# A change to a kernel

A Trainium2 kernel in raw Bass. Each change is traced through the code before it is run; then its result is given, and at the end why.

## The inputs

The reference program's inputs, by name, type and shape:

~~~text
L0_attn_x: float32 [2, 1024, 128]
L0_attn_W_qkv: float32 [384, 128]
L0_attn_W_out: float32 [128, 128]
L0_ffn_W1: float32 [8, 128, 512]
L0_ffn_b1: float32 [8, 512]
L0_ffn_W2: float32 [8, 512, 128]
L0_ffn_b2: float32 [8, 128]
L0_c: float32 [2, 128]
L0_wmod: float32 [128, 768]
~~~

## The kernel

This version passes the check below. Parts that the changes do not touch are left out, as marked.

~~~python
from contextlib import ExitStack
import concourse.bass as bass
from concourse import mybir
F32 = mybir.dt.float32
F16 = mybir.dt.float16
I32 = mybir.dt.int32
ALU = mybir.AluOpType
ACT = mybir.ActivationFunctionType
AX = mybir.AxisListType
P = 128
B, L, E = 2, 1024, 128
HEADS = 16
D = E // HEADS
CHUNK = 32
HALF = 4
HALVES = L // (P * HALF)
STEPS = B * HALVES
TILES = B * L // P
CPT = P // CHUNK
CPH = HALF * CPT
HG = P // CHUNK
GROUPS = HEADS // HG
GW = HG * D + HG
NUM = HG * D
OW = GROUPS * GW
EXPERTS = 8
FF = 512
FC = FF // P
SLOTS = TILES + EXPERTS - 1
PLACES = TILES
NO_PLACE = EXPERTS * PLACES
LN_EPS = 1e-5
SCALE = float(D) ** -0.5
RSQRT_SEED = float(0x5F3759DF)
W = HALF * P
SPREAD = 32.0
def build(nc, x_d, wqkv_d, wout_d, w1_d, b1_d, w2_d, b2_d, c_d, wmod_d, out_d):
    rows_d = nc.dram_tensor("rows_x1_h2", (B * L, 2 * E), F32, kind="Internal").ap()
    with ExitStack() as ctx:
        def sb(name, shape, dtype=F32):
            return ctx.enter_context(nc.sbuf_tensor(name, [P, *shape], dtype))
        def sem(name):
            return ctx.enter_context(nc.semaphore(name))
        ps = ctx.enter_context(nc.psum_tensor("ps", [P, 8, 512], F32))
# ... lines 45 to 58 left out
        row_mod = sb("row_mod", [B, 4, E])
        gates = sb("gates", [B, 2, E])
        row_cb1 = sb("row_cb1", [B, E])
        w1 = sb("w1", [EXPERTS + 1, FF])
        w2 = sb("w2", [EXPERTS + 1, FC, E])
        b1_rows = sb("b1_rows", [P])
        b1 = sb("b1", [(EXPERTS + 1) * FC])
        b2_pair = sb("b2_pair", [EXPERTS, E])
        ident = sb("ident", [P])
        before = sb("before", [P], F16)
# ... lines 69 to 80 left out
        den_mask = sb("den_mask", [HG])
        def two(name, shape, dtype=F32):
            return [sb(f"{name}{h}", shape, dtype) for h in range(2)]
        def one(name, shape, dtype=F32):
            return [sb(name, shape, dtype)] * 2
# ... lines 86 to 93 left out
        rs_b = sb("rs_b", [TILES])
        xn = two("xn", [HALF, E])
        part_a = sb("part_a", [5 * W + CPH * HG * CHUNK])
        h_t, e_q, e_k, k_t, e_kt_rows = [[part_a[:, k * W:(k + 1) * W]] * 2 for k in range(5)]
# ... lines 98 to 102 left out
        q_t = [arena[:, h * W:(h + 1) * W] for h in range(2)]
        q_hi = two("q_hi", [W], F16)
        q_lo = two("q_lo", [W], F16)
        k_hi = one("k_hi", [W], F16)
        k_lo = one("k_lo", [W], F16)
        kx_all = sb("kx_all", [2, 2, CPH, HG, CHUNK], F16)
        kx_hi = [kx_all[:, 0, h, :, :, :] for h in range(2)]
        kx_lo = [kx_all[:, 1, h, :, :, :] for h in range(2)]
        k_tok = two("k_tok", [HALF, P])
        v_tok = two("v_tok", [HALF, GROUPS, GW])
        vx = [arena[:, 2 * W + h * CPH * OW:2 * W + (h + 1) * CPH * OW]
              .rearrange("p (c g n) -> p c g n", c=CPH, g=GROUPS) for h in range(2)]
# ... lines 115 to 117 left out
        b2 = part[0][:, :, :, :].rearrange("p t c o -> p (t c o)")[:, 0:(EXPERTS + 1) * E] \
            .rearrange("p (e d) -> p e d", d=E)
        state = two("state", [HALF + 1, OW])
        den = two("den", [HEADS])
        rden = two("rden", [HEADS])
        heads_out = one("heads_out", [HALF, E])
        a_t = one("a_t", [W])
# ... lines 125 to 128 left out
        gate_sgn = a_t[0][:, :].rearrange("p (b k e) -> p b k e", b=B, k=2)
        rt_s = two("rt_s", [2 * HALF])
        rt_t = two("rt_t", [2 * HALF])
        rt_i = two("rt_i", [2 * HALF], I32)
        rt_f = two("rt_f", [2 * HALF])
        rt_m = two("rt_m", [2 * HALF])
        rt_g = sb("rt_g", [TILES])
        rt_r = two("rt_r", [2 * HALF])
        rt_k = two("rt_k", [2 * HALF])
        rt_i2 = sb("rt_i2", [2 * HALF], I32)
        rt_i3 = sb("rt_i3", [2 * HALF], I32)
        onehot = sb("onehot", [TILES, EXPERTS], F16)
        earlier = sb("earlier", [STEPS - 1, EXPERTS], F16)
        rank_sb = sb("rank_sb", [HALF, EXPERTS])
        rank8 = two("rank8", [2 * HALF, EXPERTS])
        oh_place = two("oh_place", [2 * HALF, P], F16)
        oh_token = two("oh_token", [2 * HALF, P], F16)
        table = sb("table", [P])
        table16 = sb("table16", [P], F16)
        total = sb("total", [EXPERTS])
        tot_i = sb("tot_i", [EXPERTS], I32)
        tiles_of = sb("tiles_of", [EXPERTS])
        ends = two("ends", [EXPERTS])
        passed = sb("passed", [SLOTS, EXPERTS])
        weighed = sb("weighed", [SLOTS, EXPERTS])
        slot_g = sb("slot_g", [SLOTS])
        slot_b = sb("slot_b", [SLOTS])
        slot_c = sb("slot_c", [SLOTS])
        slot_gi = sb("slot_gi", [SLOTS], I32)
        slot_gm = sb("slot_gm", [SLOTS], I32)
        pick = sb("pick", [SLOTS], F16)
        tok_f = sb("tok_f", [SLOTS])
        tok_e = sb("tok_e", [SLOTS])
        src_f = sb("src_f", [SLOTS])
        src_i = sb("src_i", [SLOTS], I32)
        dst_f = sb("dst_f", [SLOTS])
        dst_i = sb("dst_i", [SLOTS], I32)
        second = sb("second", [SLOTS])
        first = sb("first", [SLOTS])
        got = arena[:, :].rearrange("p (n a e) -> p n a e", n=SLOTS, a=2)
        h_row = two("h_row", [E])
        h_hi = two("h_hi", [P], F16)
        h_lo = two("h_lo", [P], F16)
        w1_now = [flat[:, k * 2 * FF:(k + 1) * 2 * FF].bitcast(F16).rearrange("p (x a f) -> p x a f", x=2, a=2)
                  for k in range(2)]
        hid = [part[0][:, :, :, :].rearrange("p t c o -> p (t c o)")[:, k * 2 * FF:(k + 1) * 2 * FF]
               .rearrange("p (x c t) -> p x c t", x=2, c=FC) for k in range(2)]
        b2_now = kx_all[:, :, :, :, :, :].rearrange("p a h c k m -> p (a h c k m)").bitcast(F32)[:, 0:SLOTS * E] \
            .rearrange("p (n e) -> p n e", n=SLOTS)
        b1_now = sb("b1_now", [SLOTS, 2 * FC])
        y_b = sb("y_b", [E])
        gate_a = sb("gate_a", [E])
        gate_b = sb("gate_b", [E])
        y_g = sb("y_g", [E])
        done = got[:, :, 0, :]
        in_small = sem("in_small")
        in_x0 = sem("in_x0")
        in_x = sem("in_x")
        in_w1 = sem("in_w1")
        in_w2 = sem("in_w2")
        in_b2 = sem("in_b2")
        const = sem("const")
        masks = sem("masks")
        setup_pe = sem("setup_pe")
        setup_act = sem("setup_act")
        setup_dve = sem("setup_dve")
        dve_cols = sem("dve_cols")
        dve_gates = sem("dve_gates")
        dve_stats = sem("dve_stats")
        b2_ready = sem("b2_ready")
        dve_xn = sem("dve_xn")
        pool_xn = sem("pool_xn")
        pe_xT = sem("pe_xT")
        pe_q = sem("pe_q")
        pe_k = sem("pe_k")
        pe_vT = sem("pe_vT")
        pe_kv = sem("pe_kv")
        pe_vx = sem("pe_vx")
        pe_qk = sem("pe_qk")
        pe_ds = sem("pe_ds")
        pe_o = sem("pe_o")
# ... lines 210 to 231 left out
        dve_sm = sem("dve_sm")
        dve_st = sem("dve_st")
        dve_ao = sem("dve_ao")
        dve_x1 = sem("dve_x1")
        dve_h2 = sem("dve_h2")
        dve_perm = sem("dve_perm")
        pool_oh = sem("pool_oh")
        pool_v = sem("pool_v")
        dve_oh = sem("dve_oh")
        dve_v = sem("dve_v")
        dve_run = sem("dve_run")
        pe_total = sem("pe_total")
        dve_pick = sem("dve_pick")
        pe_slots = sem("pe_slots")
        dve_slots = sem("dve_slots")
        rows_out = sem("rows_out")
        gathered_even = sem("gathered_even")
        gathered_odd = sem("gathered_odd")
        gathered = (gathered_even, gathered_odd)
        act_row = sem("act_row")
        pe_hT = sem("pe_hT")
        act_hT = sem("act_hT")
        act_w1hi = sem("act_w1hi")
        pool_w1lo = sem("pool_w1lo")
        act_bias = sem("act_bias")
        dve_w1 = sem("dve_w1")
        dve_hlo = sem("dve_hlo")
        pe_w1 = sem("pe_w1")
        act_hid = sem("act_hid")
        dve_hid = sem("dve_hid")
        pe_y2 = sem("pe_y2")
        y_free = sem("y_free")
        dve_done = sem("dve_done")
        scattered = sem("scattered")
        turns = sem("turns")
        def wait_alone(eng, semaphore, value):
            eng.wait_ge(semaphore, value)
            eng.sem_inc(turns, 1)
        TURNS = range(-1, STEPS + 1)
        def parts_of(u):
            return u + 1 < STEPS, 0 <= u < STEPS, u > 0
        def banks_of(s):
            return (3, 2, 0, 1, 5) if s == 0 else (3, 2, 3, 2, 3)
        block = ctx.enter_context(nc.Block())
        @block.sync
        def _(sp):
            with nc.allow_non_contiguous_dma(reason="rows of experts"):
                sp.dma_start(x_all[:, 0:HALF, :], x_d[0:W, :].rearrange("(t p) e -> p t e", p=P)).then_inc(in_x0, 16)
                sp.dma_start(c_rows[0:B, :], c_d).then_inc(in_small, 16)
                sp.dma_start(wqkv[:, :, :], wqkv_d.rearrange("(g o) e -> o g e", o=P)).then_inc(in_small, 16)
                sp.dma_start(wmod[:, :], wmod_d).then_inc(in_small, 16)
                sp.dma_start(wout[:, :], wout_d).then_inc(in_small, 16)
                sp.dma_start(b1_rows[0:EXPERTS * FC, :], b1_d.rearrange("e (c p) -> (e c) p", p=P)).then_inc(in_small, 16)
                sp.dma_start(x_all[:, HALF:, :], x_d[W:, :].rearrange("(t p) e -> p t e", p=P)).then_inc(in_x, 16)
                sp.dma_start(b2[:, 0:EXPERTS, :], b2_d.rearrange("e d -> (e d)").partition_broadcast(P)
                             .rearrange("p (e d) -> p e d", d=E)).then_inc(in_b2, 16)
                sp.dma_start(b2[:, EXPERTS, :], b2_d[0, :].partition_broadcast(P)).then_inc(in_b2, 16)
                w1_v = w1_d.rearrange("e d f -> d e f")
                w2_v = w2_d.rearrange("e (c p) d -> p e c d", p=P)
                for e in range(EXPERTS):
                    sp.dma_start(w1[:, e, :], w1_v[:, e, :]).then_inc(in_w1, 16)
                    sp.dma_start(w2[:, e, :, :], w2_v[:, e, :, :]).then_inc(in_w2, 16)
                sp.dma_start(w1[:, EXPERTS, :], w1_v[:, 0, :]).then_inc(in_w1, 16)
                sp.dma_start(w2[:, EXPERTS, :, :], w2_v[:, 0, :, :]).then_inc(in_w2, 16)
                for s in range(STEPS):
                    sp.wait_ge(dve_h2, s + 1)
                    if s:
                        sp.wait_ge(rows_out, 16 * s)
                    sp.dma_start(rows_d[s * W:(s + 1) * W, :].rearrange("(t p) c -> p t c", p=P),
                                 rows[s % 2][:, :, :, :].rearrange("p t a e -> p t (a e)")).then_inc(rows_out, 16)
                sp.wait_ge(rows_out, 16 * STEPS)
        @block.gpsimd
        def _(pool):
# ... lines 305 to 332 left out
            def floor(y, f, i, m):
                g.tensor_copy(i, y)
                pool.drain()
                g.tensor_copy(f, i)
                pool.drain()
                g.tensor_tensor(m, f, y, ALU.subtract)
                pool.drain()
                g.tensor_scalar(m, m, 0.0, None, ALU.is_gt)
                pool.drain()
                g.tensor_tensor(f, f, m, ALU.subtract)
                pool.drain()
            def rest(x, f, divisor, out, m):
                g.tensor_scalar(m, f, -float(divisor), None, ALU.mult)
                pool.drain()
                g.tensor_tensor(out, x, m, ALU.add)
                pool.drain()
            def expert_of(c):
# ... lines 350 to 370 left out
                for j in range(HALF):
                    last = g.tensor_tensor(earlier[:, c + 1, :], earlier[:, c if j == 0 else c + 1, :],
                                           onehot[:, c * HALF + j, :], ALU.add)
                    if j < HALF - 1:
# ... lines 375 to 400 left out
            def norm_x(s):
                if s >= 2:
                    pool.wait_ge(pe_xT, s - 1)
                for j in range(HALF):
                    t = s * HALF + j
                    last = g.tensor_scalar(xn[s % 2][:, j, :], x_all[:, t, :], mean_var[:, t, 0:1], rstd[:, t:t + 1],
                                           ALU.subtract, ALU.mult)
                last.then_inc(pool_xn, 1)
# ... lines 409 to 428 left out
            def gather(n):
                if n >= 2:
                    pool.wait_ge(gathered[n % 2], 16 * (n // 2))
                g.indirect_dma_start(out=got[:, n, :, :].rearrange("p a e -> p (a e)"), out_offset=None,
                                     in_=rows_d, in_offset=bass.IndirectOffsetOnAxis(ap=src_i[:, n:n + 1], axis=0)
                                     ).then_inc(gathered[n % 2], 16)
            ahead = 4
            for n in range(ahead):
                gather(n)
            for n in range(SLOTS):
                if n + ahead < SLOTS:
                    gather(n + ahead)
                pool.wait_ge(dve_done, n + 1)
                g.indirect_dma_start(out=out_d, out_offset=bass.IndirectOffsetOnAxis(ap=dst_i[:, n:n + 1], axis=0),
                                     in_=done[:, n, :], in_offset=None, bounds_check=B * L - 1, oob_is_err=False
                                     ).then_inc(scattered, 16)
            pool.wait_ge(scattered, 16 * SLOTS)
        @block.scalar
        def _(act):
            a = nc.scalar
            act.wait_ge(setup_pe, 1)
            a.activation(silu_tmp[:, :], ps[:, 0, 0:B], ACT.Exp, scale=-1.0)
            a.activation(c_t[:, :], ps[:, 0, 0:B], ACT.Copy).then_inc(setup_act, 1)
            a.activation(w_t[:, :], ps[:, 1, 0:3 * E], ACT.Copy)
            a.activation(wo_t[:, :], ps[:, 2, 0:E], ACT.Copy)
            a.activation(b1[:, 0:EXPERTS * FC], ps[:, 3, 0:EXPERTS * FC], ACT.Copy, scale=SPREAD ** 2)
            a.activation(b1[:, EXPERTS * FC:], ps[:, 3, 0:FC], ACT.Copy, scale=SPREAD ** 2).then_inc(setup_act, 1)
            act.wait_ge(dve_cols, 1)
            def spread_values(s, f):
                act.wait_ge(pe_vx, s * CPT + f + 1)
                a.activation(vx[s % 2][:, 4 * f:4 * f + 4, :, 0:NUM].rearrange("p c g n -> p (c g) n"),
                             ps[:, 2 + f % 2, :].rearrange("p (c n) -> p c n", n=NUM), ACT.Copy).then_inc(act_vx, 1)
            def high_parts(s):
                act.wait_ge(dve_q, s + 1)
                a.activation(q_hi[s % 2][:, :], q_t[s % 2][:, :], ACT.Copy, scale=SPREAD).then_inc(act_qhi, 1)
                act.wait_ge(dve_k, s + 1)
                a.activation(k_hi[s % 2][:, :], k_t[s % 2][:, :], ACT.Copy, scale=SPREAD).then_inc(act_khi, 1)
            for u in TURNS:
                has_a, has_b, has_c = parts_of(u)
                s, h, b = u + 1, (u + 1) % 2, (u + 1) // HALVES
                c = u - 1
                if has_c and has_b:
                    act.wait_ge(pe_aT, c + 1)
                    if c == 0:
                        act.wait_ge(dve_gates, 1)
                    a.activation(a_t[0][:, :], ps[:, 6, :], ACT.Copy).then_inc(act_aT, 1)
                elif has_c:
                    for n in range(2):
                        act.wait_ge(pe_aT, c + 1 + n)
                        a.activation(a_t[0][:, n * 2 * P:(n + 1) * 2 * P], ps[:, 2 - 2 * n, 0:2 * P],
                                     ACT.Copy).then_inc(act_aT, 1)
                if has_a:
                    act.wait_ge(pe_xT, s + 1)
                    bank_q, bank_k, bank_v, *bank_kv = banks_of(s)
                    a.activation(h_t[h][:, :], ps[:, 2, :], ACT.Identity, scale=col_ca1[:, b:b + 1],
                                 bias=col_sa[:, b:b + 1]).then_inc(act_h, 1)
                    act.wait_ge(pe_q, s + 1)
                    if s:
                        act.wait_ge(dve_q, s)
                    a.activation(e_q[h][:, :], ps[:, bank_q, :], ACT.Exp)
                    a.activation(q_t[h][:, :], ps[:, bank_q, :], ACT.Relu).then_inc(act_eq, 1)
                    act.wait_ge(pe_k, s + 1)
                    if s:
                        act.wait_ge(dve_klo, s)
                    a.activation(e_k[h][:, :], ps[:, bank_k, :], ACT.Exp)
                    a.activation(k_t[h][:, :], ps[:, bank_k, :], ACT.Relu).then_inc(act_ek, 1)
                    if s == 0:
                        high_parts(s)
                    act.wait_ge(pe_vT, s + 1)
                    if s == 0:
                        act.wait_ge(masks, 1)
                    else:
                        act.wait_ge(pe_vx, s * CPT)
                    for k in range(HG):
                        last = a.activation(vx_t[h][:, :, k, :], ps[:, bank_v, :].rearrange("p (c m) -> p c m", m=CHUNK),
                                            ACT.Copy, scale=head_mask[:, k:k + 1])
                    last.then_inc(act_vTx, 1)
                    if s:
                        high_parts(s)
                    for n in range(2):
# ... lines 509 to 513 left out
                        a.activation(e_kt[h][:, two_tiles, :], kv[:, :, 0:P], ACT.Exp)
                        a.activation(k_tok[h][:, two_tiles, :], kv[:, :, 0:P], ACT.Relu)
                        for t in range(2):
                            last = a.activation(v_tok[h][:, 2 * n + t, :, 0:NUM],
                                                kv[:, t, P:].rearrange("p (g c) -> p g c", g=GROUPS), ACT.Copy)
                        last.then_inc(act_vt, 1)
                if u == 3:
                    act.wait_ge(in_w1, 16 * (EXPERTS + 1))
                    act.wait_ge(dve_kt, 2 * STEPS)
                    a.activation(w1_parts[:, :, 0, :], w1[:, :, :], ACT.Copy, scale=SPREAD).then_inc(act_w1hi, 1)
                if u >= 2 and u - 2 < STEPS - 2:
                    act.wait_ge(pe_rank, u - 1)
                    if u > 2:
                        act.wait_ge(pool_v, u - 2)
                    a.activation(rank_sb[:, :, :].rearrange("p t e -> p (t e)"), ps[:, 6, 0:HALF * EXPERTS],
                                 ACT.Copy).then_inc(act_rank, 1)
                if has_a:
                    spread_values(s, 0)
                    spread_values(s, 1)
                    if s:
                        act.wait_ge(dve_klo, s + 1)
                        for k in range(HG):
                            last = a.activation(kx_lo[h][:, :, k, :],
                                                k_lo[h][:, :].rearrange("p (c m) -> p c m", m=CHUNK),
                                                ACT.Copy, scale=head_mask[:, k:k + 1])
                        last.then_inc(act_kx, 1)
                    spread_values(s, 2)
                    spread_values(s, 3)
            def stage_biases(n):
                expert = act.value_load(slot_gm[0:1, bass.ds(n, 1)], min_val=0, max_val=EXPERTS - 1)
                a.activation(b1_now[:, bass.ds(n, 1), :].rearrange("p a c -> p (a c)"),
                             b1[:, bass.ds(expert * FC, 2 * FC)], ACT.Copy)
                a.activation(b2_now[:, bass.ds(n, 1), :].rearrange("p a e -> p (a e)"),
                             b2_pair[:, bass.ds(expert, 1), :].rearrange("p a e -> p (a e)"), ACT.Copy).then_inc(act_bias, 1)
            def row(n, k):
                a.activation(h_row[k][:, :], got[:, bass.ds(n, 1), 1, :].rearrange("p a e -> p (a e)"),
                             ACT.Copy).then_inc(act_row, 1)
            def column(k):
                a.activation(h_hi[k][:, :], ps[:, 6 + k, 0:P], ACT.Copy, scale=SPREAD).then_inc(act_hT, 1)
            def relu_first(n, k):
                for c in range(FC):
                    last = a.activation(hid[k][:, 0, c, :], ps[:, 2 * k, c * P:(c + 1) * P], ACT.Relu,
                                        bias=b1_now[:, bass.ds(n, 1), c])
                last.then_inc(act_hid, 1)
            act.wait_ge(dve_slots, 1)
            act.wait_ge(b2_ready, 1)
            stage_biases(0)
            for n in range(2):
                act.wait_ge(gathered[n], 16)
                row(n, n)
                act.wait_ge(pe_hT, n + 1)
                column(n)
            stage_biases(1)
            act.drain()
            with act.Fori(0, SLOTS // 2 - 1) as i:
                for k in range(2):
                    n = i * 2 + k
                    wait_alone(act, gathered[k], i * 16 + 32)
                    row(n + 2, k)
                    wait_alone(act, pe_w1, n * 2 + 1)
                    relu_first(n, k)
                    stage_biases(n + 2)
                    wait_alone(act, pe_hT, n + 3)
                    wait_alone(act, pe_w1, n * 2 + 2)
                    column(k)
            for n in range(SLOTS - SLOTS % 2 - 2, SLOTS):
                k = n % 2
                if n + 2 < SLOTS:
                    act.wait_ge(gathered[k], 16 * (n // 2 + 2))
                    row(n + 2, k)
                act.wait_ge(pe_w1, 2 * n + 1)
                relu_first(n, k)
                if n + 2 < SLOTS:
                    stage_biases(n + 2)
                    act.wait_ge(pe_hT, n + 3)
                    act.wait_ge(pe_w1, 2 * n + 2)
                    column(k)
        @block.vector
        def _(dve):
            v = nc.vector
            order = dve.drain
            def statistics(src, stats_of, means):
                for j, x in enumerate(src):
                    v.bn_stats(out=stats_of[:, j, :], in_=x)
                order()
                for j in range(len(src)):
                    v.bn_aggr(out=means[:, j, :], in_=stats_of[:, j, :])
                order()
            def root_seed(means, r, x):
                v.tensor_scalar(x, means[:, :, 1], LN_EPS, None, ALU.add)
                order()
                v.tensor_scalar(r.bitcast(I32), x.bitcast(I32), -0.5, RSQRT_SEED, ALU.mult, ALU.add)
                order()
            def root_steps(r, x, steps):
                ra, rb = rs_a[:, 0:x.shape[1]], rs_b[:, 0:x.shape[1]]
                for _ in range(steps):
                    v.scalar_tensor_tensor(ra, r, -0.5, x, ALU.mult, ALU.mult)
                    order()
                    v.tensor_tensor(rb, ra, r, ALU.mult)
                    order()
                    v.scalar_tensor_tensor(r, rb, 1.5, r, ALU.add, ALU.mult)
                    order()
            dve.wait_ge(in_x0, 16)
            statistics([x_all[:, j, :] for j in range(HALF)], stats, mean_var)
            root_seed(mean_var[:, 0:HALF, :], rstd[:, 0:HALF], var[:, 0:HALF])
            root_steps(rstd[:, 0:HALF], var[:, 0:HALF], 3)
            dve.wait_ge(setup_act, 1)
# ... lines 621 to 655 left out
            def make_gates():
# ... lines 657 to 668 left out
                order()
                v.tensor_tensor(gates[:, :, :, :], gate_abs[:, :, :, :], gate_sgn[:, :, :, :], ALU.mult)
                order()
                v.tensor_scalar(gates[:, :, 1, :], gates[:, :, 1, :], 0.5, None, ALU.mult)
                dve.wait_ge(setup_act, 2)
                v.tensor_tensor(wo_g[:, :, :], gates[:, :, 0, :], wo_t[:, :].unsqueeze(1).broadcast_to([P, B, E]),
                                ALU.mult).then_inc(dve_gates, 1)
            def mask_attention(s, r):
                dve.wait_ge(pe_qk, GROUPS * s + r + 1)
                if s and r == 0:
                    dve.wait_ge(pe_o, HALF * s)
                v.tensor_tensor(attn[s % 2][:, r, :, :], ps[:, r % 2, :].rearrange("p (c l) -> p c l", l=CHUNK),
                                causal[:, :].unsqueeze(1).broadcast_to([P, CPH, CHUNK]),
                                ALU.mult).then_inc(dve_at, 1)
            def mask_sums(s, j):
                h = s % 2
                dve.wait_ge(pe_ds, HALF * s + j + 1)
                v.tensor_tensor(part[h][:, j, :, :].rearrange("p (a c) o -> p a c o", a=2),
                                ps[:, 4:6, 0:2 * OW].rearrange("p a (c o) -> p a c o", c=2),
                                state_mask[:, :].unsqueeze(1).unsqueeze(1).broadcast_to([P, 2, 2, OW]),
                                ALU.mult).then_inc(dve_sm, 1)
                order()
                before_tile = state[h][:, j, :] if (j or s % HALVES == 0) else state[1 - h][:, HALF, :]
                v.tensor_tensor(state[h][:, j + 1, :], before_tile, part[h][:, j, CPT - 1, :],
                                ALU.add).then_inc(dve_st, 1)
# ... lines 694 to 706 left out
            def scale_x1(c):
                for j in range(HALF):
                    v.scalar_tensor_tensor(xn2[:, j, :], rows[c % 2][:, j, 0, :], mean_var2[:, j, 0:1],
                                           row_cb1[:, c // HALVES, :], ALU.subtract, ALU.mult)
            def make_h2(c):
                for j in range(HALF):
                    last = v.scalar_tensor_tensor(rows[c % 2][:, j, 1, :], xn2[:, j, :], rstd2[:, j:j + 1],
                                                  row_mod[:, c // HALVES, 1, :], ALU.mult, ALU.add)
                last.then_inc(dve_h2, 1)
            for u in TURNS:
# ... lines 717 to 727 left out
                if has_c:
# ... lines 729 to 732 left out
                    if has_b:
                        v.tensor_tensor(rows[hc][:, :, 0, :], ps[:, 7, :].rearrange("p (t e) -> p t e", e=E),
                                        x_all[:, c * HALF:(c + 1) * HALF, :], ALU.add).then_inc(dve_x1, 1)
                    else:
                        for n in range(2):
                            dve.wait_ge(pe_y, c + 1 + n)
# ... lines 739 to 743 left out
                if has_b:
                    mask_attention(u, 1)
                if has_c and not late:
                    root_seed(mean_var2[:, :, :], rstd2[:, :], var[:, 0:HALF])
                    root_steps(rstd2[:, :], var[:, 0:HALF], 1)
                if has_b:
                    mask_sums(u, 1)
                    order()
                if has_c and not late:
                    root_steps(rstd2[:, :], var[:, 0:HALF], 2)
                if has_b:
# ... lines 755 to 758 left out
                if has_a:
# ... lines 760 to 763 left out
                    v.scalar_tensor_tensor(k_t[h][:, :], e_k[h][:, :], 1.0, k_t[h][:, :], ALU.min,
                                           ALU.add).then_inc(dve_k, 1)
                if has_c and not late:
                    scale_x1(c)
                if has_b:
                    mask_sums(u, 2)
                if has_b:
                    mask_attention(u, 3)
                if has_c and not late:
                    if not has_b:
                        order()
# ... lines 775 to 889 left out
            v.tensor_tensor(slot_c[:, :], iota_row[:, 0:SLOTS], slot_b[:, :], ALU.subtract)
            v.tensor_scalar(slot_gm[:, :], slot_gi[:, :], EXPERTS - 1, None, ALU.bitwise_and)
            dve.wait_ge(pe_perm, STEPS - 1)
            v.tensor_tensor(table16[:, :], table[:, :], ps[:, 4, 0:P], ALU.add)
            order()
            v.scalar_tensor_tensor(slot_c[:, :], slot_g[:, :], float(PLACES), slot_c[:, :], ALU.mult, ALU.add)
            order()
            v.tensor_scalar(pick[:, :], slot_c[:, :], part_f[:, 0:1], None, ALU.is_equal).then_inc(dve_pick, 1)
            dve.wait_ge(pe_slots, 1)
            v.tensor_copy(tok_f[:, :], ps[:, 2, 0:SLOTS])
            order()
            v.tensor_scalar(tok_e[:, :], tok_f[:, :], 0.5, part_far[:, 0:1], ALU.is_lt, ALU.mult)
            v.tensor_scalar(src_f[:, :], tok_f[:, :], -1.0, 0.0, ALU.add, ALU.max)
            v.tensor_scalar(second[:, :], tok_f[:, :], L + 0.5, None, ALU.is_gt)
            v.tensor_scalar(first[:, :], tok_f[:, :], L + 0.5, None, ALU.is_lt)
            order()
            v.tensor_copy(src_i[:, :], src_f[:, :])
            v.tensor_tensor(dst_f[:, :], tok_e[:, :], src_f[:, :], ALU.add)
            order()
            v.tensor_copy(dst_i[:, :], dst_f[:, :]).then_inc(dve_slots, 1)
            order()
            v.memset(den[0][:, :], 0.0).then_inc(y_free, 2)
            def stage_w1(n, k):
                expert = dve.value_load(slot_gm[0:1, bass.ds(n, 1)], min_val=0, max_val=EXPERTS - 1)
                v.tensor_copy(w1_now[k][:, :, :, :], w1_parts[:, bass.ds(expert, 2), :, :]).then_inc(dve_w1, 1)
            def low_part(n, k):
                dve.wait_ge(act_hT, n + 1)
                v.scalar_tensor_tensor(h_lo[k][:, :], ps[:, 6 + k, 0:P], SPREAD, h_hi[k][:, :], ALU.mult,
                                       ALU.subtract).then_inc(dve_hlo, 1)
            def relu_second(n, k):
                dve.wait_ge(act_bias, n + 1)
                dve.wait_ge(pe_w1, n * 2 + 2)
                for c in range(FC):
                    last = v.tensor_scalar(hid[k][:, 1, c, :], ps[:, 2 * k + 1, c * P:(c + 1) * P],
                                           b1_now[:, bass.ds(n, 1), FC + c], 0.0, ALU.add, ALU.max)
                last.then_inc(dve_hid, 1)
            def gate_of(n):
                v.tensor_scalar(gate_a[:, :], gates[:, 1, 1, :], second[:, bass.ds(n, 1)], None, ALU.mult)
                order()
                v.scalar_tensor_tensor(gate_b[:, :], gates[:, 0, 1, :], first[:, bass.ds(n, 1)], gate_a[:, :],
                                       ALU.mult, ALU.add)
            def finish(n, k):
                dve.wait_ge(pe_y2, n + 1)
                v.scalar_tensor_tensor(y_b[:, :], ps[:, 4 + k, 0:E], 1.0 / SPREAD ** 2,
                                       b2_now[:, bass.ds(n, 1), :].rearrange("p a e -> p (a e)"),
                                       ALU.mult, ALU.add).then_inc(y_free, 1)
                order()
                v.tensor_tensor(y_g[:, :], y_b[:, :], gate_b[:, :], ALU.mult)
                order()
                x1 = got[:, bass.ds(n, 1), 0, :].rearrange("p a e -> p (a e)")
                v.tensor_tensor(x1, y_g[:, :], x1, ALU.add).then_inc(dve_done, 1)
            def slot(n, k):
                stage_w1(n + 2, k)
                gate_of(n)
                low_part(n + 2, k)
                relu_second(n + 1, 1 - k)
                finish(n, k)
            dve.wait_ge(pool_w1lo, 1)
            dve.wait_ge(pe_y, STEPS + 1)
            for n in range(2):
                stage_w1(n, n)
                low_part(n, n)
            relu_second(0, 0)
            with dve.Fori(0, SLOTS // 2 - 1) as i:
                slot(i * 2, 0)
                slot(i * 2 + 1, 1)
            for n in range(SLOTS - SLOTS % 2 - 2, SLOTS - 1):
                if n + 2 < SLOTS:
                    slot(n, n % 2)
                else:
                    gate_of(n)
                    relu_second(n + 1, (n + 1) % 2)
                    finish(n, n % 2)
            gate_of(SLOTS - 1)
            finish(SLOTS - 1, 0)
        @block.tensor
        def _(pe):
            def mm(out, lhsT, rhs, start=True, stop=True, **k):
                return nc.tensor.matmul(out, lhsT, rhs, start=start, stop=stop, **k)
            def tr(out, src, n=P):
                return nc.tensor.transpose(out, src, ident[0:n, 0:n])
            pe.wait_ge(const, 1)
            pe.wait_ge(in_small, 80)
            tr(ps[:, 0, 0:B], c_rows[0:B, :], B)
            for k in range(3):
                tr(ps[:, 1, k * P:(k + 1) * P], wqkv[:, k, :])
            tr(ps[:, 2, 0:P], wout[:, :])
            tr(ps[:, 3, 0:EXPERTS * FC], b1_rows[0:EXPERTS * FC, :], EXPERTS * FC).then_inc(setup_pe, 1)
            def chunk_attention(s, r):
                h, i = s % 2, GROUPS * s + r
                if r == 0:
                    pe.wait_ge(dve_qlo, s + 1)
                    pe.wait_ge(dve_kx, s + 1)
                    if s:
                        pe.wait_ge(act_kx, s)
                if i >= 2:
                    pe.wait_ge(dve_at, i - 1)
                rp = slice(r * CHUNK, (r + 1) * CHUNK)
                for c in range(CPH):
                    o = ps[:, r % 2, c * CHUNK:(c + 1) * CHUNK]
                    cs = slice(c * CHUNK, (c + 1) * CHUNK)
                    hi = kx_hi[h][rp, c, :, :].rearrange("p k m -> p (k m)")
                    lo = kx_lo[h][rp, c, :, :].rearrange("p k m -> p (k m)")
                    mm(o, hi, q_hi[h][rp, cs], stop=False)
# ... lines 994 to 996 left out
            def chunk_sums(s, j):
                h = s % 2
                if j == 0:
                    pe.wait_ge(dve_kt, 2 * s + 2)
                if HALF * s + j:
                    pe.wait_ge(dve_sm, HALF * s + j)
                for c in range(CPT):
                    n = (c + 1) * CHUNK
                    last = mm(ps[:, 4 + c // 2, (c % 2) * OW:(c % 2 + 1) * OW], k_tok[h][0:n, j, :],
                              v_tok[h][0:n, j, :, :].rearrange("p g c -> p (g c)"))
                last.then_inc(pe_ds, 1)
            def outputs(s, j):
# ... lines 1009 to 1015 left out
                elif j == 0:
                    if s == 0:
                        pe.wait_ge(dve_gates, 1)
                    elif s >= 2:
                        pe.wait_ge(act_rank, s - 1)
                    else:
                        pe.wait_ge(act_aT, s)
                elif s >= 3:
                    pe.wait_ge(dve_perm, s - 2)
                elif s:
                    pe.wait_ge(dve_x1, s)
                at_start = state[h][:, j, :] if (j or s % HALVES == 0) else state[1 - h][:, HALF, :]
                mm(ps[:, bank, 0:OW], q_t[h][:, j * P:(j + 1) * P], at_start, stop=False, skip_group_check=True)
                for c in range(1, CPT):
# ... lines 1030 to 1037 left out
                last.then_inc(pe_o, 1)
            def ranks(bank, first, n, c):
                out = ps[:, bank, 0:n * EXPERTS].rearrange("p (t e) -> p t e", e=EXPERTS)
                mm(out, before[:, :], onehot[:, first:first + n, :], stop=False, skip_group_check=True)
                for j in range(n - 1):
                    mm(out[:, j + 1:, :], ones[:, :],
                       onehot[:, first + j:first + j + 1, :].broadcast_to([P, n - 1 - j, EXPERTS]),
                       start=False, skip_group_check=True)
                mm(out, ones[:, :], earlier[:, c:c + 1, :].broadcast_to([P, n, EXPERTS]),
                   start=False, skip_group_check=True).then_inc(pe_rank, 1)
            def places(bank, k, n):
                for j in range(n):
                    last = mm(ps[:, bank, 0:P], oh_token[k][:, j, :], oh_place[k][:, j, :], start=(j == 0),
                              stop=(j == n - 1))
                last.then_inc(pe_perm, 1)
            def outputs_transposed(s, j):
                pe.wait_ge(dve_ao, HALF * s + j + 1)
                t = tr(ps[:, 2 - 2 * (j // 2), (j % 2) * P:(j % 2 + 1) * P], heads_out[s % 2][:, j, :])
                if j % 2:
                    t.then_inc(pe_aT, 1)
            def spread(s, f):
                if s == 0 and f < 2:
                    pe.wait_ge(act_vTx, 1)
                elif f < 2:
                    pe.wait_ge(act_vt, 2 * s + f + 1)
                else:
                    pe.wait_ge(act_vx, s * CPT + f - 1)
                for i in range(4):
                    last = tr(ps[:, 2 + f % 2, i * P:(i + 1) * P], vx_t[s % 2][:, 4 * f + i, :, :].rearrange("p k m -> p (k m)"))
                last.then_inc(pe_vx, 1)
            def by_token(s, n):
                for t in range(2):
                    j = 2 * n + t
                    last = mm(ps[:, banks_of(s)[3 + n], t * 256:t * 256 + 256], h_t[s % 2][:, j * P:(j + 1) * P], w_t[:, E:])
                last.then_inc(pe_kv, 1)
            for u in TURNS:
# ... lines 1074 to 1080 left out
                if u == 0:
                    spread(0, 2)
                    spread(0, 3)
                if has_c and has_b:
                    pe.wait_ge(dve_ao, HALF * (c + 1))
                    for j in range(HALF):
# ... lines 1087 to 1090 left out
                if has_c:
                    for j in range(HALF):
                        if has_b:
                            bank, place, count = 7, j, 1
                        else:
                            bank, place, count = 3 - 2 * (j // 2), j % 2, 1 + j // 2
                        pe.wait_ge(act_aT, c + count)
                        last = mm(ps[:, bank, place * P:(place + 1) * P], a_t[0][:, j * P:(j + 1) * P],
                                  wo_g[:, c // HALVES, :])
                        if j == HALF - 1 or not has_b and j == 1:
                            last.then_inc(pe_y, 1)
                if u < 0:
# ... lines 1103 to 1106 left out
                if has_a:
                    if s == 0:
                        pe.wait_ge(setup_act, 2)
                        pe.wait_ge(dve_xn, 1)
                    else:
                        pe.wait_ge(pool_xn, s)
                        pe.wait_ge(act_vx, CPT * s - 1)
# ... lines 1114 to 1152 left out
                if u == 3:
                    pe.wait_ge(pool_v, 1)
                    pe.wait_ge(dve_x1, u)
                    places(7, 0, HALF)
                if u >= 2 and u - 2 < STEPS - 2:
                    pe.wait_ge(pool_oh, u - 1)
                    ranks(6, (u - 2) * HALF, HALF, u - 2)
# ... lines 1160 to 1162 left out
                if has_b:
                    for j in range(HALF):
                        outputs(u, j)
                        if has_a and j < 2:
                            spread(s, 2 + j)
                        if u == STEPS - 1 and j >= 1:
                            outputs_transposed(u, j - 1)
                if u == STEPS - 1:
# ... lines 1171 to 1178 left out
            last.then_inc(pe_total, 1)
            pe.wait_ge(dve_v, 1)
            places(4, 1, 2 * HALF)
            pe.wait_ge(dve_pick, 1)
            mm(ps[:, 2, 0:SLOTS], table16[:, :], pick[:, :]).then_inc(pe_slots, 1)
            def row_transposed(k):
                tr(ps[:, 6 + k, 0:P], h_row[k][:, :]).then_inc(pe_hT, 1)
            def hidden(k):
                for x in range(2):
                    for c in range(FC):
                        o, cs = ps[:, 2 * k + x, c * P:(c + 1) * P], slice(c * P, (c + 1) * P)
                        mm(o, w1_now[k][:, x, 0, cs], h_hi[k][:, :], stop=False)
                        mm(o, w1_now[k][:, x, 0, cs], h_lo[k][:, :], start=False, stop=False)
                        last = mm(o, w1_now[k][:, x, 1, cs], h_hi[k][:, :], start=False)
                    last.then_inc(pe_w1, 1)
            def second_layer(k, x, expert):
                for c in range(FC):
                    last = mm(ps[:, 4 + k, 0:E], hid[k][:, x, c, :],
                              w2[:, bass.ds(expert + x, 1), c, :].rearrange("p a e -> p (a e)"),
                              start=(x == 0 and c == 0), stop=(x == 1 and c == FC - 1))
                return last
            pe.wait_ge(in_w2, 16 * (EXPERTS + 1))
            pe.wait_ge(dve_slots, 1)
            for k in range(2):
                pe.wait_ge(act_row, k + 1)
                row_transposed(k)
            pe.wait_ge(dve_w1, 1)
            pe.wait_ge(dve_hlo, 1)
            hidden(0)
            def slot(n, k):
                expert = pe.value_load(slot_gm[0:1, bass.ds(n, 1)], min_val=0, max_val=EXPERTS - 1)
                pe.wait_ge(act_row, n + 3)
                row_transposed(k)
                pe.wait_ge(dve_w1, n + 2)
                pe.wait_ge(dve_hlo, n + 2)
                hidden(1 - k)
                pe.wait_ge(y_free, n + 1)
                pe.wait_ge(act_hid, n + 1)
                second_layer(k, 0, expert)
                pe.wait_ge(dve_hid, n + 1)
                second_layer(k, 1, expert).then_inc(pe_y2, 1)
            with pe.Fori(0, SLOTS // 2 - 1) as i:
                slot(i * 2, 0)
                slot(i * 2 + 1, 1)
            for n in range(SLOTS - SLOTS % 2 - 2, SLOTS):
                k = n % 2
                expert = pe.value_load(slot_gm[0:1, n:n + 1], min_val=0, max_val=EXPERTS - 1)
                if n + 2 < SLOTS:
                    pe.wait_ge(act_row, n + 3)
                    row_transposed(k)
                if n + 1 < SLOTS:
                    pe.wait_ge(dve_w1, n + 2)
                    pe.wait_ge(dve_hlo, n + 2)
                    hidden(1 - k)
                pe.wait_ge(y_free, n + 1)
                pe.wait_ge(act_hid, n + 1)
                second_layer(k, 0, expert)
                pe.wait_ge(dve_hid, n + 1)
                second_layer(k, 1, expert).then_inc(pe_y2, 1)
_INS = ["L0_attn_x", "L0_attn_W_qkv", "L0_attn_W_out", "L0_ffn_W1", "L0_ffn_b1", "L0_ffn_W2", "L0_ffn_b2",
        "L0_c", "L0_wmod"]
def kernel(**inputs):
    import numpy as np
    import concourse.bacc as bacc
    from concourse.bass_utils import run_bass_kernel_spmd
    nc = bacc.Bacc("TRN2", target_bir_lowering=False, num_devices=1)
    arrays, aps = {}, []
    for name in _INS:
        a = np.ascontiguousarray(inputs[name])
        if name == "L0_attn_x":
            a = a.reshape(B * L, E)
        arrays[f"in_{name}"] = a
        aps.append(nc.dram_tensor(f"in_{name}", a.shape, mybir.dt.from_np(a.dtype), kind="ExternalInput").ap())
    out = nc.dram_tensor("out_rows", (B * L, E), F32, kind="ExternalOutput").ap()
    build(nc, *aps, out)
    r = run_bass_kernel_spmd(nc, [arrays], core_ids=[0])
    return r.results[0]["out_rows"].reshape(B, L, E)
~~~

## The check

Each version is built for the chip and then run in the instruction-level simulator with its race detector on. The run must end, and the outputs must be finite and agree with the reference within bounds. A version can fail by a data race, a semaphore race, a deadlock, NaN or inf, wrong values, a read of memory that it has not written, or a refusal by the build. The simulator fills memory that was never written with NaN and refuses most reads of bytes that still belong to an earlier tile. The race detector takes semaphore waits and drains, with what follows from them, as order. Queue order serves between TensorE's matmuls and transposes, except in the row-tile case below; on another engine it does not order a compute instruction's write after an earlier compute instruction's read, whatever the distance. It also counts as data races, when nothing orders them, two engines on one PSUM bank and 32-partition quadrant, reads included; two matmuls from different row tiles of one tiling mode into one bank and quadrant; and two Pool instructions in which different Q7 cores both read or both write the same 16 partitions, the cores being counted from each operand's start partition. A wait on an engine's compute instruction covers its earlier compute instructions. Most reads of SBUF or PSUM bytes last written under another tensor's name are refused, padding included.

## Change 1, to the kernel above

~~~diff
--- before.py
+++ after.py
@@ -177,7 +177,7 @@
             .rearrange("p (n e) -> p n e", n=SLOTS)
         b1_now = sb("b1_now", [SLOTS, 2 * FC])
         y_b = sb("y_b", [E])
-        gate_a = sb("gate_a", [E])
+        gate_a = two("gate_a", [E])
         gate_b = sb("gate_b", [E])
         y_g = sb("y_g", [E])
         done = got[:, :, 0, :]
@@ -258,7 +258,9 @@
         dve_hlo = sem("dve_hlo")
         pe_w1 = sem("pe_w1")
         act_hid = sem("act_hid")
+        act_hid2 = sem("act_hid2")
         dve_hid = sem("dve_hid")
+        act_gate = sem("act_gate")
         pe_y2 = sem("pe_y2")
         y_free = sem("y_free")
         dve_done = sem("dve_done")
@@ -555,6 +557,14 @@
                     last = a.activation(hid[k][:, 0, c, :], ps[:, 2 * k, c * P:(c + 1) * P], ACT.Relu,
                                         bias=b1_now[:, bass.ds(n, 1), c])
                 last.then_inc(act_hid, 1)
+            def relu_second(n, k):
+                for c in range(FC // 2, FC):
+                    last = a.activation(hid[k][:, 1, c, :], ps[:, 2 * k + 1, c * P:(c + 1) * P], ACT.Relu,
+                                        bias=b1_now[:, bass.ds(n, 1), FC + c])
+                last.then_inc(act_hid2, 1)
+            def gate_second(n, k):
+                a.activation(gate_a[k][:, :], gates[:, 1, 1, :], ACT.Copy, scale=second[:, bass.ds(n, 1)]
+                             ).then_inc(act_gate, 1)
             act.wait_ge(dve_slots, 1)
             act.wait_ge(b2_ready, 1)
             stage_biases(0)
@@ -572,9 +582,11 @@
                     row(n + 2, k)
                     wait_alone(act, pe_w1, n * 2 + 1)
                     relu_first(n, k)
+                    wait_alone(act, pe_w1, n * 2 + 2)
+                    relu_second(n, k)
+                    gate_second(n, k)
                     stage_biases(n + 2)
                     wait_alone(act, pe_hT, n + 3)
-                    wait_alone(act, pe_w1, n * 2 + 2)
                     column(k)
             for n in range(SLOTS - SLOTS % 2 - 2, SLOTS):
                 k = n % 2
@@ -583,10 +595,12 @@
                     row(n + 2, k)
                 act.wait_ge(pe_w1, 2 * n + 1)
                 relu_first(n, k)
+                act.wait_ge(pe_w1, 2 * n + 2)
+                relu_second(n, k)
+                gate_second(n, k)
                 if n + 2 < SLOTS:
                     stage_biases(n + 2)
                     act.wait_ge(pe_hT, n + 3)
-                    act.wait_ge(pe_w1, 2 * n + 2)
                     column(k)
         @block.vector
         def _(dve):
@@ -919,14 +933,13 @@
             def relu_second(n, k):
                 dve.wait_ge(act_bias, n + 1)
                 dve.wait_ge(pe_w1, n * 2 + 2)
-                for c in range(FC):
+                for c in range(FC // 2):
                     last = v.tensor_scalar(hid[k][:, 1, c, :], ps[:, 2 * k + 1, c * P:(c + 1) * P],
                                            b1_now[:, bass.ds(n, 1), FC + c], 0.0, ALU.add, ALU.max)
                 last.then_inc(dve_hid, 1)
-            def gate_of(n):
-                v.tensor_scalar(gate_a[:, :], gates[:, 1, 1, :], second[:, bass.ds(n, 1)], None, ALU.mult)
-                order()
-                v.scalar_tensor_tensor(gate_b[:, :], gates[:, 0, 1, :], first[:, bass.ds(n, 1)], gate_a[:, :],
+            def gate_of(n, k):
+                dve.wait_ge(act_gate, n + 1)
+                v.scalar_tensor_tensor(gate_b[:, :], gates[:, 0, 1, :], first[:, bass.ds(n, 1)], gate_a[k][:, :],
                                        ALU.mult, ALU.add)
             def finish(n, k):
                 dve.wait_ge(pe_y2, n + 1)
@@ -940,7 +953,7 @@
                 v.tensor_tensor(x1, y_g[:, :], x1, ALU.add).then_inc(dve_done, 1)
             def slot(n, k):
                 stage_w1(n + 2, k)
-                gate_of(n)
+                gate_of(n, k)
                 low_part(n + 2, k)
                 relu_second(n + 1, 1 - k)
                 finish(n, k)
@@ -957,10 +970,10 @@
                 if n + 2 < SLOTS:
                     slot(n, n % 2)
                 else:
-                    gate_of(n)
+                    gate_of(n, n % 2)
                     relu_second(n + 1, (n + 1) % 2)
                     finish(n, n % 2)
-            gate_of(SLOTS - 1)
+            gate_of(SLOTS - 1, 0)
             finish(SLOTS - 1, 0)
         @block.tensor
         def _(pe):
@@ -1216,6 +1229,7 @@
                 pe.wait_ge(act_hid, n + 1)
                 second_layer(k, 0, expert)
                 pe.wait_ge(dve_hid, n + 1)
+                pe.wait_ge(act_hid2, n + 1)
                 second_layer(k, 1, expert).then_inc(pe_y2, 1)
             with pe.Fori(0, SLOTS // 2 - 1) as i:
                 slot(i * 2, 0)
@@ -1234,6 +1248,7 @@
                 pe.wait_ge(act_hid, n + 1)
                 second_layer(k, 0, expert)
                 pe.wait_ge(dve_hid, n + 1)
+                pe.wait_ge(act_hid2, n + 1)
                 second_layer(k, 1, expert).then_inc(pe_y2, 1)
 _INS = ["L0_attn_x", "L0_attn_W_qkv", "L0_attn_W_out", "L0_ffn_W1", "L0_ffn_b1", "L0_ffn_W2", "L0_ffn_b2",
         "L0_c", "L0_wmod"]
~~~

### Trace

1. The hunks, in order.
- `gate_a` becomes two SBUF buffers of [128, E] fp32.
- Two semaphores are added, `act_hid2` and `act_gate`.
- ScalarE gains `relu_second` (reads `ps[:, 2k+1, c*128:(c+1)*128]` for c = 2, 3; writes `hid[k][:, 1, c, :]`; increments `act_hid2`) and `gate_second` (reads `gates[:, 1, 1, :]` and `second`, writes `gate_a[k]`, increments `act_gate`).
- ScalarE loop: the `pe_w1 >= 2n+2` wait moves up, ahead of `relu_second`, `gate_second`, `stage_biases`.
- ScalarE tail: the same move, now outside the `if n + 2 < SLOTS` block.
- VectorE `relu_second` keeps only c = 0, 1 of bank 2k+1; `gate_of` loses its first multiply and its `order()`, and waits on `act_gate >= n+1`.
- VectorE callers pass k to `gate_of`.
- TensorE waits on `act_hid2 >= n+1` before `second_layer(k, 1, expert)`, in loop and tail.

2. Constants. TILES = 2·1024/128 = 16, SLOTS = 16 + 8 − 1 = 23, FC = 4. The loops run i = 0..9, so n = 0..19; the tails start at 23 − 1 − 2 = 20. ScalarE and TensorE tails cover n = 20, 21, 22. The VectorE tail covers 20, 21 and then `gate_of(22, 0)`, whose k matches 22 % 2.

3. Who reads bank 2k+1, and when? `hidden(k)` writes `ps[:, 2 * k + x, ...]` and does `last.then_inc(pe_w1, 1)` once per x. The first `hidden(0)` fills banks 0 and 1 and brings `pe_w1` to 2. After the change two engines read bank 1 for slot 0:
- VectorE: `relu_second(0, 0)` before its loop, after `dve.wait_ge(act_bias, 1)` and `dve.wait_ge(pe_w1, 2)`, reads `ps[:, 1, 0:256]` on all 128 partitions.
- ScalarE: trip i = 0, k = 0, after `wait_alone(act, pe_w1, 2)`, reads `ps[:, 1, 256:512]` on all 128 partitions.

The columns are disjoint, but bank and quadrants are the same. The Trainium skill, PSUM — Partial Sum Buffer, states that a ScalarE read beside a VectorE read on one bank and quadrant raises a collision even at disjoint columns. The check counts this as a data race, reads included. An order between the two is therefore required.

4. Is the ScalarE read ordered after the VectorE read? ScalarE's waits before it are `dve_slots >= 1`, `b2_ready >= 1`, `gathered[0] >= 16`, `pe_hT >= 1`, `gathered[1] >= 16`, `pe_hT >= 2`, `gathered[0] >= 32`, `pe_w1 >= 1`, `pe_w1 >= 2`.
- `dve_slots` is incremented on the `dst_i` copy, well before `relu_second(0, 0)`.
- `pe_w1 = 2` follows TensorE's waits `dve_w1 >= 1` and `dve_hlo >= 1`, which are `stage_w1(0, 0)` and `low_part(0, 0)`, both earlier on VectorE than its read.
- `gathered[0] >= 32` is `gather(2)`, one of the four `ahead` gathers issued before any `dve_done` wait.
- The increment of `b2_ready` is in lines left out. VectorE's read needs `act_bias >= 1`, which ScalarE gives only after passing `b2_ready`, so that increment cannot follow the read.

`dve_hid`, the one semaphore raised by VectorE's read, is waited on only by TensorE in the printed lines, and TensorE reaches that wait after `pe_w1 = 2`. No chain leads this way.

5. Is the VectorE read ordered after the ScalarE read? VectorE's waits in the preamble are `pool_w1lo`, `pe_y`, `act_hT >= 1`, `act_hT >= 2`, `act_bias >= 1`, `pe_w1 >= 2`. `act_hT = 2` is `column(1)` and `act_bias = 1` is `stage_biases(0)`, both before ScalarE's loop. The first `act_gate` wait comes in `slot(0, 0)`, after the read. Both reads are released by the same increment, `pe_w1` reaching 2, and nothing lies between them: bank 1 is an unordered pair at slot 0.

6. Later trips. In VectorE's `slot(n, k)`, `relu_second(n+1, 1-k)` follows `act_gate >= n+1` and `act_hT >= n+3`, both raised in ScalarE's trip n. ScalarE's `relu_second(n+1)` is in trip n+1, after `pe_w1 >= 2n+4`, which needs `dve_hlo >= n+2`, that is `low_part(n+1)` from the previous slot. For n = 0: bank 3, both released by `pe_w1 = 4`. For n = 9: slot 10, bank 1, `pe_w1 = 22`. For the last, slot 22: bank 1, `pe_w1 = 46`. The pair recurs in all 23 slots.

7. Is there a cycle of waits? VectorE `gate_of(n)` needs ScalarE's `gate_second(n)`, which needs `gathered[k] >= 16i+32` and `pe_w1 >= 2n+2`. `hidden` for slot n runs in TensorE's slot n−1 and needs `dve_w1`, `dve_hlo >= n+1`, given in VectorE's slot n−1. `gather(n+2)` is issued in Pool's trip n−2, after `dve_done >= n−2`, which is `finish(n−3)`. All dependencies point backwards. `act_hid2` and `act_gate` each reach 23, matching the last waits at n+1 = 23. No deadlock.

8. `gate_a[k]` reuse. ScalarE writes it at trip n+2 after `pe_w1 >= 2n+6`. That `hidden` needs `dve_hlo >= n+3`, which is `low_part(n+2)`, issued on VectorE right after `gate_of(n)`; the wait covers that earlier read. For n = 20, `slot(20, 0)` still runs `low_part(22)`, so trip 22 is covered too. The read is behind `act_gate >= n+1`.

9. New ScalarE reads of `gates` and `second`. `second` is written before the `dst_i` copy that raises `dve_slots`, and `act.wait_ge(dve_slots, 1)` covers it. The printed writes of `gates` precede `dve_gates`, which ScalarE waits on at c == 0. A Copy with a pointer scale is already used with `head_mask`; whether a register offset is accepted on `scale` is not settled by the printed lines, though `bias` takes one.

10. The removed `order()` in `gate_of`. The write of `gate_b` must follow the read in `finish(n−1)`: `y_g = y_b * gate_b` has an `order()` directly after it, so that holds. The read in `finish(n)` comes after the `order()` that follows `y_b`, which drains the write.

11. `hid[k][:, 1, 2:4]` and bank reuse. ScalarE's write at slot n+2 follows `pe_w1 >= 2n+6`, raised by a matmul queued after `second_layer` of slot n; the wait covers it. The next `hidden` into bank 2k+1 follows `act_hid2 >= n+1` on TensorE. `b1_now[n]` is written two trips earlier, with `act.drain()` for slots 0 and 1; for n ≥ 2 this is the same relation that `relu_first` has, and it is not met before slot 2.

12. Weighing. The unordered ScalarE and VectorE reads of bank 1 at slot 0 hold on every schedule, come first among the new accesses, and repeat in each slot. A build refusal of the register-offset scale or of two more semaphores is possible but unsupported by the printed lines. The forecast is a data race, reported as a PSUM bank conflict between the two `relu_second` functions.

Verdict before the run: it fails with a data race (chance of passing: 3 in 100).

### Result

The version failed with a data race.

~~~text
PsumBankConflict: PSUM bank conflict (core 0): Activation READ(ps) and the earlier DVE READ(ps) both use PSUM bank 1, partitions 0-31, and nothing orders them: the earlier instruction is DVE instruction #407 and engine Activation is only synchronized with DVE instructions through #403.
Prior Instruction I-1762 : DVE TensorScalarPtr out=[dt.float32@part_set+640:[[2304, 128], [1, 128]]] in=[dt.float32@ps_set+640:[[4096, 128], [1, 128]], dt.float32@b1_now_set+5:[[184, 128], [8, 1]], 0] op0=AluOpType.add reverse0=False op1=AluOpType.max reverse1=False apply_transpose=False is_tensor_scalar_addr=False is_scalar_tensor_tensor=False is_tensor_tensor_scan=False negate_second_output=False  update:S[dve_hid]++1
Current Instruction I-823 : ACT Activation out=[dt.float32@part_set+768:[[2304, 128], [1, 128]]] in=[dt.float32@ps_set+768:[[4096, 128], [1, 128]], dt.float32@b1_now_set:R[Activation_tmp_821][[184, 128], [8, 1]], 1, 0] func=ActivationFunctionType.Relu 
~~~

## Trying a fix

Steps 3 to 5 found this: DVE #407 (I-1762, raising `dve_hid`) and Activation I-823 are slot 0's two `relu_second` reads of bank 1, while Activation is synchronized only through #403. Making ScalarE wait for `dve_hid` in loop and tail orders every slot and keeps the split.

~~~diff
--- before.py
+++ after.py
@@ -584,4 +584,5 @@
                     relu_first(n, k)
                     wait_alone(act, pe_w1, n * 2 + 2)
+                    wait_alone(act, dve_hid, n + 1)
                     relu_second(n, k)
                     gate_second(n, k)
@@ -597,4 +598,5 @@
                 relu_first(n, k)
                 act.wait_ge(pe_w1, 2 * n + 2)
+                act.wait_ge(dve_hid, n + 1)
                 relu_second(n, k)
                 gate_second(n, k)
~~~

`dve_hid >= n + 1` puts ScalarE's read after VectorE's in all 23 slots. VectorE's `relu_second(n)` runs in its preamble or in slot n-1 and needs only ScalarE's trip n-1, so no cycle arises; the count reaches 23. TensorE already waits for both halves before rewriting the bank. The new risks are 20 more increments of `turns` and a fault in the new gate path that the conflict hid, both small. Chance of passing: 88 in 100.

The patched version passed the check.

The pass bears out the added order: no cycle of waits, no data race left and right values; the patched version was not run on a chip. The patch cures the fault and keeps the column split and the gate move. It gives up the overlap of the two halves, and `gate_second` also waits behind it. Neither hunk was tested alone. "needs only ScalarE's trip n-1" is false: `dve.wait_ge(pe_w1, n * 2 + 2)` needs TensorE's `hidden` too.

## Why change 1 failed

The rule is the one in the Trainium skill, PSUM — Partial Sum Buffer: two engines need an order on one bank and quadrant, even for reads of disjoint columns. That page reports a collision error and wrong data on trn2 when such reads overlap in time, so a chip would be at risk (not run). Before the change ScalarE read bank `2 * k` and VectorE bank `2 * k + 1`, which kept them apart.

The trace in hindsight. Steps 3 to 5 decided it, and they hold. One detail of step 7 is false: `slot(n, k)` runs `stage_w1(n + 2, k)` and `low_part(n + 2, k)`, so `dve_w1` and `dve_hlo` reach n+1 in VectorE's slot n−2 (before its loop for n = 0 and 1), not in slot n−1; the dependencies still point backwards, so the conclusion of step 7 stands. Step 4 placed the increment of `b2_ready`, in left-out lines, by inference; the first message agrees with it. Step 9 covered only the printed writes of `gates`. The first run reached the race detector, so the build accepted the register-offset `scale` and both new semaphores, the doubts of steps 9 and 12. The patched version keeps the lines that steps 7 to 11 examined and passed, so they hold no deadlock and no second fault with the added wait in place; the first run stopped at the bank conflict and does not test them without that wait. The recurrence in later slots (step 6) was not seen by itself, as the first message reports slot 0 only and the patch orders every slot.

To carry over. When PSUM evacuation is shared between ScalarE and VectorE, list the bank and quadrant of every read per engine: two engines on one bank and quadrant need an order between them even at disjoint columns, and a common wait on the producing matmul gives none.
